# A change to a kernel

A Trainium2 kernel in Tile for eight cores. Each change is traced through the code before it is run; then its result is given, and at the end why.

## The inputs

From the reference program:

~~~python
kernel_name = 'mk_cond_resid_d2_seqx_r4_b4075b'
~~~

The reference program's inputs, by name, type and shape, before any split over the cores:

~~~text
x: bfloat16 [64, 64, 256]
cond_1024: bfloat16 [64, 256]
L0_cond_weight: bfloat16 [512, 512]
L0_cond_bias: bfloat16 [512]
L1_cond_gate_w: bfloat16 [768, 4]
L1_cond_gate_b: bfloat16 [4]
L1_cond_time_w: bfloat16 [256, 8]
L1_cond_time_b: bfloat16 [8]
L1_cond_ew1: bfloat16 [4, 256, 1024]
L1_cond_eb1: bfloat16 [4, 1024]
L1_cond_ew2: bfloat16 [4, 1024, 256]
L1_cond_eb2: bfloat16 [4, 256]
L1_cond_sw1: bfloat16 [256, 1024]
L1_cond_sb1: bfloat16 [1024]
L1_cond_sw2: bfloat16 [1024, 256]
L1_cond_sb2: bfloat16 [256]
~~~

## The kernel

This version passes the check below.

~~~python
import numpy as np
from contextlib import ExitStack
import concourse.bass as bass
from concourse import mybir
from concourse.libnrt import PhysicalAddress
from concourse.replica_groups import get_dma_mask_from_physical, logical_to_physical_core_id
BF = mybir.dt.bfloat16
F32 = mybir.dt.float32
ALU = mybir.AluOpType
ACT = mybir.ActivationFunctionType
ENG = mybir.EngineType
AX = mybir.AxisListType
TB = 8
T = 64
U = 256
E = 4
HEAD = 21
GROUPS = [(0, 8), (8, 21), (21, 32), (32, 42), (42, 50), (50, 57), (57, 64)]
WINDOW = 610.0
MM = 27.0
BLOCKS = [(0, 16), (16, 32), (32, 48), (48, 64)]
def live(g):
    t0, t1 = GROUPS[g]
    drop = (2,) if t1 <= HEAD else (1,) if t0 >= HEAD and t1 <= 2 * HEAD else ()
    return [e for e in (0, 1, 3, 2) if e not in drop]
def input_shard_spec():
    ax = ("core_a", "core_b", "hbm")
    return {"x": (ax, None, None), "cond_1024": (ax, None)}
def kernel(tc, ins, outs):
    nc = tc.nc
    out = outs[0]
    ng = len(GROUPS)
    with ExitStack() as es:
        cp = es.enter_context(tc.sbuf_pool(name="const", bufs=1))
        wk = es.enter_context(tc.sbuf_pool(name="work", bufs=2))
        x = ins["x"]
        xtok = cp.tile([128, 4, U], BF, name="xtok")
        w0 = cp.tile([128, 4, 512], BF, name="w0")
        w0d = ins["L0_cond_weight"][:, :].rearrange("(k p) n -> p k n", p=128)
        h0 = cp.tile([TB, U], BF, name="h0")
        brow = cp.tile([128, 512], BF, name="brow")
        rows = cp.tile([128, 128], BF, name="rows")
        def load_x(g, eng):
            eng.dma_start(out=xtok[:, g, :], in_=x[:, 16 * g:16 * g + 16, :].rearrange("b t u -> t b u"))
        nc.sync.dma_start(out=w0[:, 2:4, :], in_=w0d[:, 2:4, :])
        nc.scalar.dma_start(out=w0[:, 0:2, :], in_=w0d[:, 0:2, :])
        load_x(0, nc.sync)
        nc.scalar.dma_start(out=h0[:], in_=ins["cond_1024"][:, :])
        nc.vector.memset(brow[:], 0.0)
        nc.vector.memset(brow[0:1, 0:256], 1.0)
        nc.scalar.dma_start(out=brow[1:2, :], in_=ins["L0_cond_bias"][None, :])
        nc.scalar.preload_act_table_set("gelu_apprx_tanh_and_others")
        ident = cp.tile([128, 128], BF, name="ident")
        warm = cp.tile([128, 512], BF, name="warm")
        nc.gpsimd.memset(warm[:], 0.0)
        nc.gpsimd.memset(ident[:], 1.0)
        nc.gpsimd.affine_select(out=ident[:], in_=ident[:], compare_op=ALU.is_equal, fill=0.0, base=0,
                                pattern=[[-1, 128]], channel_multiplier=1)
        ones = cp.tile([128, 128], BF, name="ones")
        nc.gpsimd.memset(ones[:], 1.0)
        D0 = [[cp.tile([128, 8, 4], F32, name=f"d0_{q}{i}") for i in range(2)] for q in range(2)]
        for q in range(2):
            for i in range(2):
                nc.gpsimd.memset(D0[q][i][:, :, 0], 0.0)
                nc.gpsimd.memset(D0[q][i][:, :, 1], -1.0)
                nc.gpsimd.memset(D0[q][i][:, :, 3], 1.0)
        for g in range(1, 4):
            load_x(g, nc.sync)
        nc.vector.memset(rows[:], 0.0)
        nc.sync.dma_start(out=rows[0:32, :], in_=ins["L1_cond_eb1"][:, :].rearrange("e (c p) -> (e c) p", p=128))
        nc.sync.dma_start(out=rows[32:40, :], in_=ins["L1_cond_sb1"][:].rearrange("(c p) -> c p", p=128))
        nc.sync.dma_start(out=rows[40:48, :], in_=ins["L1_cond_eb2"][:, :].rearrange("e (c p) -> (e c) p", p=128))
        nc.sync.dma_start(out=rows[48:50, :], in_=ins["L1_cond_sb2"][:].rearrange("(c p) -> c p", p=128))
        w1 = [cp.tile([128, 2, 1024], BF, name=f"w1_{e}") for e in range(5)]
        w2 = [cp.tile([128, 8, U], BF, name=f"w2_{e}") for e in range(5)]
        for e in (4, 0, 1, 3, 2):
            a, b = (ins["L1_cond_sw1"][:, :], ins["L1_cond_sw2"][:, :]) if e == 4 else (ins["L1_cond_ew1"][e, :, :], ins["L1_cond_ew2"][e, :, :])
            nc.sync.dma_start(out=w1[e][:], in_=a.rearrange("(k p) n -> p k n", p=128))
            nc.sync.dma_start(out=w2[e][:], in_=b.rearrange("(k p) n -> p k n", p=128))
        rx = [cp.tile([64, 16, U], BF, name=f"rx{b}") for b in range(4)]
        for b in range(4):
            nc.sync.dma_start(out=rx[b][:], in_=warm[0:64, None, 0:U].to_broadcast([64, 16, U]))
        gw = cp.tile([128, 6, E], BF, name="gw")
        nc.gpsimd.dma_start(out=gw[:], in_=ins["L1_cond_gate_w"][:, :].rearrange("(a p) e -> p a e", p=128))
        tw = cp.tile([128, 2, 8], BF, name="tw")
        nc.gpsimd.dma_start(out=tw[:], in_=ins["L1_cond_time_w"][:, :].rearrange("(k p) e -> p k e", p=128))
        gb = cp.tile([TB, 12], BF, name="gb")
        nc.gpsimd.dma_start(out=gb[:, 0:4], in_=ins["L1_cond_gate_b"][None, :].broadcast_to([TB, 4]))
        nc.gpsimd.dma_start(out=gb[:, 4:12], in_=ins["L1_cond_time_b"][None, :].broadcast_to([TB, 8]))
        GT = cp.tile([128, 4, 2, E], BF, name="GT")
        gs = cp.tile([128, 6, E], F32, name="gs")
        nc.gpsimd.tensor_scalar(out=gs[:, 0:2, :], in0=gw[:, 0:2, :], scalar1=1.0 / 64, scalar2=None, op0=ALU.mult)
        nc.gpsimd.tensor_scalar(out=gs[:, 2:6, :], in0=gw[:, 2:6, :], scalar1=1.0 / 43, scalar2=None, op0=ALU.mult)
        nc.gpsimd.tensor_tensor(out=GT[:, 0], in0=gs[:, 0:2, :], in1=gs[:, 2:4, :], op=ALU.add)
        nc.gpsimd.tensor_tensor(out=GT[:, 1], in0=gs[:, 0:2, :], in1=gs[:, 4:6, :], op=ALU.add)
        nc.gpsimd.tensor_tensor(out=gs[:, 0:2, :], in0=gs[:, 0:2, :], in1=gs[:, 2:4, :], op=ALU.add)
        nc.gpsimd.tensor_tensor(out=GT[:, 2], in0=gs[:, 0:2, :], in1=gs[:, 4:6, :], op=ALU.add)
        nc.gpsimd.tensor_scalar(out=GT[:, 3], in0=GT[:, 2], scalar1=0.5, scalar2=None, op0=ALU.mult)
        xT = cp.tile([128, 2, T * TB], BF, name="xT")
        hT0 = cp.tile([128, 2, TB], BF, name="hT0")
        H0 = cp.tile([128, 2, TB], BF, name="H0")
        rowsT = cp.tile([128, 50], F32, name="rowsT")
        D1 = [cp.tile([128, 16, 4], F32, name=f"d1_{i}") for i in range(2)]
        hist = cp.tile([128, T, 16, 4], BF, name="hist")
        x1T = cp.tile([128, 2, T * TB], BF, name="x1T")
        base = cp.tile([128, 2, T * TB], BF, name="base")
        ysb = [cp.tile([128, 2, T * TB], BF, name=f"y{e}") for e in range(E)]
        prod = [cp.tile([128, 2, T * TB], BF, name=f"pr{e}") for e in range(E)]
        mine = [cp.tile([128, U], BF, name=f"mine{b}") for b in range(4)]
        S = cp.tile([128, 5, 16], BF, name="S")
        nc.gpsimd.memset(prod[2][:, :, 0:HEAD * TB], 0.0)
        nc.gpsimd.memset(prod[1][:, :, HEAD * TB:2 * HEAD * TB], 0.0)
        pR = es.enter_context(tc.psum_pool(name="pR", bufs=1))
        ps = es.enter_context(tc.psum_pool(name="ps", bufs=2))
        R = [[pR.tile([128, T, TB], F32, name=f"R{j}{q}") for q in range(2)] for j in range(2)]
        act_q, dve_q, pe_q = [], [], []
        clock = [0]
        held = {"l1": 0, "l2": 0, "hb": 0}
        def xpose(g, cut):
            p = ps.tile([128, 2, 128], BF, name="l2")
            held["l2"] += 1
            for k in range(2):
                nc.tensor.transpose(p[:, k, :], xtok[:, g, k * 128:(k + 1) * 128], ident[:])
            def copy(c0, c1):
                nc.vector.tensor_copy(xT[:, :, g * 128 + c0:g * 128 + c1], p[:, :, c0:c1])
                if c1 == 128:
                    held["l2"] -= 1
                    have[g] = clock[0]
            for c0, c1 in zip((0,) + cut, cut + (128,)):
                dve_q.append((200.0, lambda c0=c0, c1=c1: copy(c0, c1)))
        def pre(j, q, t0, t1, first):
            o = R[j][q][:, t0:t1, :]
            col = slice(j * 256 + q * 128, j * 256 + q * 128 + 128)
            res = []
            for i, (lhsT, rhs) in enumerate(((w0[:, 0, col], xT[:, 0, t0 * TB:t1 * TB]), (w0[:, 1, col], xT[:, 1, t0 * TB:t1 * TB]),
                                             (brow[:, col], ones[:, 0:(t1 - t0) * TB]))):
                res.append(((t1 - t0) * TB / 2.4 + 3, lambda: have.get(t0 // 16, 99) < clock[0],
                            lambda i=i, lhsT=lhsT, rhs=rhs: nc.tensor.matmul(o, lhsT=lhsT, rhs=rhs, start=first and i == 0, stop=False, skip_group_check=True)))
            return res
        have = {}
        always = lambda: True
        free = lambda slot: lambda: held[slot] < 2
        wp = ps.tile([128, 512], F32, name="l1")
        def keep_warm(n):
            for _ in range(n):
                nc.tensor.matmul(wp[:], lhsT=warm[:, 0:128], rhs=warm[:], start=True, stop=True)
        with tc.manual_schedule(engines={ENG.PE, ENG.DVE}):
            keep_warm(8)
            nc.vector.tensor_scalar(out=w0[:, 2:4, :], in0=w0[:, 2:4, :], scalar1=0.5, scalar2=None, op0=ALU.mult)
            xpose(0, (32,))
            p = ps.tile([128, 2, TB], BF, name="l2")
            for k in range(2):
                nc.tensor.transpose(p[:, k, :], h0[:, k * 128:(k + 1) * 128], ident[0:TB, 0:TB])
            dve_q.pop(0)[1]()
            nc.vector.tensor_scalar(out=H0[:], in0=p[:], scalar1=2.0, scalar2=None, op0=ALU.mult)
            nc.vector.tensor_copy(D1[0][:, :, 1:3], p[:].rearrange("p k b -> p (k b)")[:, :, None].to_broadcast([128, 16, 2]))
            dve_q.append((80.0, lambda: nc.vector.tensor_copy(hT0[:], p[:])))
            hflat = hT0[:].rearrange("p k b -> p (k b)")
            for q in range(2):
                for j in range(2):
                    for _, _, go in pre(j, q, 0, 4, True):
                        go()
        def ffn(g):
            t0, t1 = GROUPS[g]
            s = slice(t0 * TB, t1 * TB)
            n = (t1 - t0) * TB
            cpb = 4
            mm = n / 2.4 + 5.0
            blocks = [b for b, (u0, u1) in enumerate(BLOCKS) if u0 < t1 and t0 < u1]
            hs, p1, p2, done = {}, {}, {}, {}
            on_dve = lambda c: c < cpb and t1 < T
            def bias(e, c):
                def go():
                    if c % cpb and on_dve(c):
                        return
                    if c % cpb == 0:
                        held["l1"] += 1
                        p1[e] = ps.tile([128, cpb, n], F32, name="l1")
                    if c == 0:
                        hs[e] = wk.tile([128, 8, 104], BF, name="hs", bufs=4)
                        done[e] = []
                    if on_dve(c):
                        return
                    r0 = e * 8 + c
                    nc.tensor.matmul(p1[e][:, c % cpb:c % cpb + 2, :], lhsT=rows[:], rhs=ident[:, r0:r0 + 2, None].to_broadcast([128, 2, n]),
                                     start=(c % cpb == 0), stop=False, skip_group_check=True)
                return (0.0 if on_dve(c) else n / 1.2 + 4.0, free("l1") if c % cpb == 0 else always, go)
            def l1(e, c, k):
                def go():
                    nc.tensor.matmul(p1[e][:, c % cpb, :], lhsT=w1[e][:, k, c * 128:c * 128 + 128], rhs=x1T[:, k, s],
                                     start=(on_dve(c) and c % cpb == 0 and k == 0), stop=(k == 1), skip_group_check=True)
                    if c % cpb == cpb - 1 and k == 1:
                        pt = p1[e]
                        o = hs[e][:, c + 1 - cpb:c + 1, 0:n]
                        def gelu(src, slot):
                            held[slot] -= 1
                            nc.scalar.activation(out=o, in_=src, func=ACT.Gelu_apprx_tanh)
                            done[e].append(clock[0])
                        def add():
                            r0 = e * 8 + c + 1 - cpb
                            hb = wk.tile([128, cpb, 104], F32, name="hb", bufs=3)
                            held["l1"] -= 1
                            held["hb"] += 1
                            nc.vector.tensor_tensor(out=hb[:, :, 0:n], in0=pt[:], in1=rowsT[:, r0:r0 + cpb, None].to_broadcast([128, cpb, n]), op=ALU.add)
                            act_q.append((cpb * n / 1.2 + 52.0, lambda: gelu(hb[:, :, 0:n], "hb")))
                        if on_dve(c):
                            dve_q.append((cpb * n / 0.96 + 65.0, add))
                        else:
                            act_q.append((cpb * n / 1.2 + 52.0, lambda: gelu(pt[:], "l1")))
                return (mm, always, go)
            def l2(e, m, c):
                def ready():
                    return c > 0 or (len(done.get(e, ())) == 8 // cpb and done[e][-1] < clock[0] and (m == 1 or held["l2"] < 2))
                def go():
                    if m == 0 and c == 0:
                        held["l2"] += 1
                        p2[e] = ps.tile([128, 2, n], F32, name="l2")
                    pt = p2[e]
                    nc.tensor.matmul(pt[:, m, :], lhsT=w2[e][:, c, m * 128:m * 128 + 128], rhs=hs[e][:, c, 0:n], start=(c == 0), stop=(c == 7))
                    if m == 1 and c == 7:
                        def evac():
                            held["l2"] -= 1
                            for b in blocks:
                                todo[b] -= 1
                            if e == 4:
                                for k in range(2):
                                    nc.vector.scalar_tensor_tensor(out=base[:, k, s], in0=pt[:, k, :], scalar=rowsT[:, 48 + k:49 + k], in1=x1T[:, k, s],
                                                                   op0=ALU.add, op1=ALU.add)
                            else:
                                nc.vector.tensor_tensor(out=ysb[e][:, :, s], in0=pt[:], in1=rowsT[:, 40 + 2 * e:42 + 2 * e, None].to_broadcast([128, 2, n]), op=ALU.add)
                        dve_q.append(((2 * n if e == 4 else 2 * n) / 0.96 + (130.0 if e == 4 else 65.0), evac))
                return (mm, ready, go)
            order = [4] + live(g)
            res = []
            for i in range(len(order) + 1):
                if i < len(order):
                    for c0 in range(0, 8, cpb):
                        res += [bias(order[i], c) for c in range(c0, c0 + cpb, 2)]
                        res += [l1(order[i], c, k) for c in range(c0, c0 + cpb) for k in range(2)]
                if i > 0:
                    res += [l2(order[i - 1], m, c) for m in range(2) for c in range(8)]
            return res
        todo = [sum(1 + len(live(g)) for g, (t0, t1) in enumerate(GROUPS) if u0 < t1 and t0 < u1) for u0, u1 in BLOCKS]
        def run_pe(budget):
            while pe_q and budget >= 0.6 * pe_q[0][0] and pe_q[0][1]():
                cost, _, go = pe_q.pop(0)
                go()
                budget -= cost
            return budget
        def run_q(q, n_ready, budget):
            while q and n_ready > 0 and budget > 0:
                if q[0][0] > budget + 60:
                    break
                cost, go = q.pop(0)
                go()
                n_ready -= 1
                budget -= cost
        def x1_of(g):
            s = slice(*GROUPS[g])
            for k in range(2):
                v = lambda a: a[:, k, GROUPS[g][0] * TB:GROUPS[g][1] * TB].rearrange("p (t b) -> p t b", b=TB)
                nc.vector.scalar_tensor_tensor(out=v(x1T), in0=hist[:, s, k * TB:(k + 1) * TB, 3], scalar=0.5, in1=v(xT), op0=ALU.mult, op1=ALU.add)
        def region_sum(i, a, t0, t1):
            with nc.allow_low_precision(reason="fp32 sums, rounded once as matmul operands"):
                nc.vector.reduce_sum(S[:, i, :].rearrange("p (k b) -> p k b", b=TB), a[:, :, t0 * TB:t1 * TB].rearrange("p k (t b) -> p k b t", b=TB), axis=AX.X)
        def last_sum():
            with nc.allow_low_precision(reason="fp32 sums, rounded once as matmul operands"):
                nc.vector.reduce_sum(S[:, 4, :], hist[:, 57:62, :, 3].rearrange("p t j -> p j t"), axis=AX.X)
        smod = cp.tile([TB, 8], F32, name="smod")
        silu = cp.tile([128, 2, TB], BF, name="silu")
        th = cp.tile([128, 16], F32, name="th")
        def mod_act():
            nc.scalar.activation(out=th[:], in_=hflat, func=ACT.Tanh, scale=0.5)
        def mod_dve():
            nc.vector.tensor_scalar(out=th[:], in0=th[:], scalar1=0.5, scalar2=0.5, op0=ALU.mult, op1=ALU.add)
            nc.vector.tensor_tensor(out=silu[:].rearrange("p k b -> p (k b)"), in0=th[:], in1=hflat, op=ALU.mult)
        pm = []
        def mod_pe():
            held["l2"] += 1
            pm.append(ps.tile([TB, 8], F32, name="l2"))
            for k in range(2):
                nc.tensor.matmul(pm[0][:], lhsT=silu[:, k, :], rhs=tw[:, k, :], start=(k == 0), stop=(k == 1))
            def fin():
                held["l2"] -= 1
                nc.vector.tensor_tensor(out=smod[:], in0=pm[0][:], in1=gb[:, 4:12], op=ALU.add)
            g2 = cp.tile([TB, 4], F32, name="g2")
            dve_q.append((80.0, fin))
            dve_q.append((200.0, lambda: nc.vector.tensor_scalar(out=smod[:, 0:4], in0=smod[:, 0:4], scalar1=1.0, scalar2=None, op0=ALU.add)))
            dve_q.append((200.0, lambda: nc.vector.tensor_tensor(out=g2[:], in0=smod[:, 0:4], in1=gb[:, 0:4], op=ALU.mult)))
            dve_q.append((200.0, lambda: nc.vector.tensor_tensor(out=smod[:, 4:8], in0=smod[:, 4:8], in1=g2[:], op=ALU.add)))
        def rows_pe():
            held["l2"] += 1
            pr = ps.tile([128, 128], BF, name="l2")
            nc.tensor.transpose(pr[:], rows[:], ident[:])
            def fin():
                held["l2"] -= 1
                nc.vector.tensor_copy(rowsT[:], pr[:, 0:50])
            dve_q.append((110.0, fin))
        pz = []
        def gate_mm(r, k, lhsT, first=False, last=False):
            if not pz:
                held["l2"] += 1
                pz.append(ps.tile([TB, E], F32, name="l2"))
            nc.tensor.matmul(pz[0][:], lhsT=lhsT, rhs=GT[:, r, k, :], start=first, stop=last, skip_group_check=True)
        def gate_early():
            res = []
            for i, r in enumerate((0, 1, 2, 2, 3)):
                for k in range(2):
                    first = i == 0 and k == 0
                    res.append((MM, free("l2") if first else always, lambda r=r, k=k, i=i, first=first: gate_mm(r, k, S[:, i, k * TB:(k + 1) * TB], first=first)))
            return res
        def gate_late(t):
            for k in range(2):
                gate_mm(3, k, hist[:, t, k * TB:(k + 1) * TB, 3], last=(t == T - 1 and k == 1))
        gend = {t1: g for g, (t0, t1) in enumerate(GROUPS)}
        gend = {t1: g for g, (t0, t1) in enumerate(GROUPS)}
        with tc.manual_schedule(engines={ENG.PE, ENG.Activation, ENG.DVE}):
            for t in range(T):
                clock[0] = t
                par = t % 2
                for k in range(2):
                    rhs = H0[:, k, :] if t == 0 else hist[:, t - 1, k * TB:(k + 1) * TB, 3]
                    for q in range(2):
                        for j in range(2):
                            col = j * 256 + q * 128
                            nc.tensor.matmul(R[j][q][:, t, :], lhsT=w0[:, 2 + k, col:col + 128], rhs=rhs,
                                             start=False, stop=True, skip_group_check=True)
                for q in range(2):
                    nc.scalar.activation(out=D0[q][par][:, :, 2], in_=R[0][q][:, t, :], func=ACT.Tanh, scale=0.5)
                    nc.scalar.activation(out=D1[par][:, q * TB:(q + 1) * TB, 0:4:3].rearrange("p i j -> p j i"),
                                         in_=R[1][q][:, t, None, :].to_broadcast([128, 2, TB]), func=ACT.Tanh)
                for q in range(2):
                    nc.vector.tensor_tensor_scan(out=hist[:, t, q * TB:(q + 1) * TB, :].rearrange("p i j -> p (i j)"),
                                                 data0=D0[q][par][:].rearrange("p i j -> p (i j)"),
                                                 data1=D1[par][:, q * TB:(q + 1) * TB, :].rearrange("p i j -> p (i j)"),
                                                 initial=0.0, op0=ALU.mult, op1=ALU.add)
                if t + 1 < T:
                    nc.vector.tensor_scalar(out=D1[1 - par][:, :, 1:3], in0=hist[:, t, :, 3:4].to_broadcast([128, 16, 2]), scalar1=0.5, scalar2=None,
                                            op0=ALU.mult)
                if t == 0:
                    for g in range(4):
                        if g < 3:
                            pe_q.append((110.0, free("l2"), lambda g=g: xpose(g + 1, ())))
                        for q in range(2):
                            for j in range(2):
                                pe_q += pre(j, q, max(4, 16 * g), 16 * g + 16, False)
                if t == 1:
                    act_q.append((100, mod_act))
                if t == 2:
                    dve_q.append((150.0, mod_dve))
                if t == 4:
                    pe_q.insert(0, (2 * MM, free("l2"), mod_pe))
                if t == 6:
                    pe_q.append((56.0, free("l2"), rows_pe))
                for i, at, a, t0, t1 in ((0, 22, x1T, 0, 21), (1, 43, x1T, 21, 42), (3, 51, xT, 57, 64), (2, 58, x1T, 42, 57)):
                    if t == at:
                        dve_q.append((61.0 + 16 * (t1 - t0), lambda i=i, a=a, t0=t0, t1=t1: region_sum(i, a, t0, t1)))
                if t == 61:
                    dve_q.insert(0, (160.0, last_sum))
                na, nd = len(act_q), len(dve_q)
                if t == 62:
                    pe_q[0:0] = gate_early()
                if t == 63:
                    pe_q.insert(0, (2 * MM, always, lambda: gate_late(62)))
                left = run_pe(WINDOW if t >= 8 else 330.0)
                if t < 8 and left > 200:
                    keep_warm(1)
                run_q(act_q, na, 500.0)
                left = 540.0
                if t + 1 in gend:
                    g = gend[t + 1]
                    x1_of(g)
                    left -= 130.0 + 2 * TB * (GROUPS[g][1] - GROUPS[g][0])
                    pe_q += ffn(g)
                run_q(dve_q, nd, left)
        print("left over PE ns", sum(i[0] for i in pe_q), len(dve_q), len(act_q))
        wv = cp.tile([128, E, TB], BF, name="wv")
        def gate_ops():
            V = nc.vector
            til = lambda n, sh: cp.tile(sh, F32, name=n)
            z, d, q, den, pr, rank = (til(n, [TB, E]) for n in ("z", "d", "q", "den", "pr", "rank"))
            m, s2, gt, both = til("m", [TB, 1]), til("s2", [TB, 1]), til("gt", [TB, E, E]), til("both", [TB, 2 * E])
            wd = cp.tile([TB, E, TB], BF, name="wd")
            cmp = []
            for e in range(E):
                if e > 0:
                    cmp.append(lambda e=e: V.tensor_scalar(out=gt[:, e, 0:e], in0=z[:, 0:e], scalar1=z[:, e:e + 1], scalar2=None, op0=ALU.is_ge))
                cmp.append(lambda e=e: V.tensor_scalar(out=gt[:, e, e:E], in0=z[:, e:E], scalar1=z[:, e:e + 1], scalar2=None, op0=ALU.is_gt))
            def spread():
                pw = ps.tile([128, E, TB], F32, name="l2")
                nc.tensor.matmul(pw[:], lhsT=ones[0:TB, 0:128], rhs=wd[:], start=True, stop=True)
                V.tensor_copy(wv[:], pw[:])
            return [
                lambda: V.tensor_tensor(out=z[:], in0=pz[0][:], in1=smod[:, 0:4], op=ALU.mult),
                lambda: V.tensor_tensor(out=z[:], in0=z[:], in1=smod[:, 4:8], op=ALU.add),
                lambda: V.reduce_max(m[:], z[:], axis=AX.X),
                cmp[0],
                lambda: V.tensor_scalar(out=d[:], in0=z[:], scalar1=m[:, 0:1], scalar2=None, op0=ALU.subtract),
                lambda: nc.scalar.activation(out=q[:], in_=d[:], func=ACT.Tanh, scale=0.5),
            ] + cmp[1:] + [
                lambda: V.reduce_sum(rank[:], gt[:], axis=AX.X),
                lambda: V.tensor_scalar(out=den[:], in0=q[:], scalar1=-1.0, scalar2=1.0, op0=ALU.mult, op1=ALU.add),
                lambda: V.reciprocal(den[:], den[:]),
                lambda: V.scalar_tensor_tensor(out=pr[:], in0=q[:], scalar=1.0, in1=den[:], op0=ALU.add, op1=ALU.mult),
                lambda: V.scalar_tensor_tensor(out=both[:, 0:E], in0=rank[:], scalar=1.5, in1=pr[:], op0=ALU.is_lt, op1=ALU.mult),
                lambda: V.tensor_scalar(out=both[:, E:2 * E], in0=pr[:], scalar1=1e-8, scalar2=None, op0=ALU.mult),
                lambda: V.reduce_sum(s2[:], both[:], axis=AX.X),
                lambda: V.reciprocal(s2[:], s2[:]),
                lambda: V.scalar_tensor_tensor(out=wd[:], in0=both[:, 0:E, None].to_broadcast([TB, E, TB]), scalar=s2[:, 0:1],
                                               in1=ident[0:TB, None, 0:TB].to_broadcast([TB, E, TB]), op0=ALU.mult, op1=ALU.mult),
                spread,
            ]
        regions = {0: [(0, 512)], 1: [(0, 168), (336, 512)], 2: [(168, 512)], 3: [(0, 512)]}
        def products(b):
            for e in range(E):
                for lo, hi in regions[e]:
                    lo, hi = max(lo, b * 128), min(hi, b * 128 + 128)
                    if lo < hi:
                        nt = (hi - lo) // TB
                        v = lambda a: a[:, :, lo:hi].rearrange("p k (t b) -> p k t b", b=TB)
                        nc.vector.tensor_tensor(out=v(prod[e]), in0=v(ysb[e]), in1=wv[:, e, None, None, :].to_broadcast([128, 2, nt, TB]), op=ALU.mult)
        def combine(b):
            po = ps.tile([128, U], F32, name="l2")
            terms = [base] + prod
            for k in range(2):
                for i, a in enumerate(terms):
                    lhsT = a[:, k, b * 128:(b + 1) * 128]
                    nc.tensor.matmul(po[:, k * 128:(k + 1) * 128], lhsT=lhsT, rhs=ident[:], start=(i == 0), stop=(i == len(terms) - 1))
            nc.scalar.copy(mine[b][:], po[:])
        with tc.manual_schedule(engines={ENG.PE, ENG.Activation, ENG.DVE}):
            gate_late(T - 1)
            if dve_q:
                dve_q.pop(0)[1]()
            ops = gate_ops()
            nxt, ready, step, made = 0, 0, 0, {}
            while nxt < 4:
                clock[0] += 1
                step += 1
                na, nd = len(act_q), len(dve_q)
                if made.get(nxt, 999) < step:
                    combine(nxt)
                    nxt += 1
                run_pe(600.0)
                for _ in range((2, 3, 5, 5, 3, 3)[step - 1] if step <= 6 else 99):
                    if ops:
                        ops.pop(0)()
                if not ops and ready < 4 and todo[ready] == 0:
                    products(ready)
                    made[ready] = step
                    ready += 1
                for _ in range(na):
                    act_q.pop(0)[1]()
                for _ in range(min(nd, 1 if ops else 3)):
                    dve_q.pop(0)[1]()
        with tc.collective(replica_groups=[list(range(8))], shared_outs=[r[:] for r in rx], sems=4) as cc:
            for arm in tc.SwitchCoreId([ENG.Pool], n=128):
                rank = arm.logical % 8
                route = {}
                root = PhysicalAddress.from_phys(logical_to_physical_core_id(arm.logical - rank))
                if rank:
                    mask = get_dma_mask_from_physical(arm.pa.phys, root.phys)
                    engines = [i for i in range(16) if mask >> i & 1]
                    for b in range(4):
                        moves = []
                        for j, i in enumerate(engines):
                            moves.append(bass.RemoteDMATransfer(
                                pieces=[([bass.Src(mine[b][8 * t:8 * t + 8, :])],
                                         [bass.Dst(rx[b][8 * rank:8 * rank + 8, t, :], rid=arm.pa.rid, pnc=root.pnc, write_sem=cc.sems[b].sem)])
                                        for t in range(j, 16, len(engines))], dma_engine_mask=1 << i))
                        cc.remote_dma_fused(moves)
                else:
                    cc.wait_entry_barrier(synchronizes=[r[:] for r in rx])
                    n = sum(get_dma_mask_from_physical(logical_to_physical_core_id(arm.logical + r), root.phys).bit_count() for r in range(1, 8))
                    for b in range(4):
                        cc.wait_inc(cc.sems[b], n, acquire=[rx[b][:]])
        for b in range(4):
            ts = slice(16 * b, 16 * b + 16)
            nc.sync.dma_start(out=out[0:8, ts, :].rearrange("b t u -> t b u"), in_=mine[b][:])
            nc.sync.dma_start(out=out[8:64, ts, :], in_=rx[b][8:64, :, :])
~~~

## The check

Each version is built for the chip and then run in the instruction-level simulator with its race detector on. The run must end, and the outputs must be finite and agree with the reference within bounds. A version can fail by a data race, a semaphore race, a deadlock, NaN or inf, wrong values, a read of memory that it has not written, or a refusal by the build. The simulator fills memory that was never written with NaN and refuses most reads of bytes that still belong to an earlier tile. Tile gives a tile its slot at its first write; tiles of one tag take their slots in the order in which the code first writes them, while other ready work may be reordered; a deadlock over slots is found when the kernel is built.

## Change 1, to the kernel above

~~~diff
--- before.py
+++ after.py
@@ -15,9 +15,11 @@
 U = 256
 E = 4
 HEAD = 21
-GROUPS = [(0, 8), (8, 21), (21, 32), (32, 42), (42, 50), (50, 57), (57, 64)]
+GROUPS = [(0, 6), (6, 13), (13, 21), (21, 32), (32, 42), (42, 50), (50, 57), (57, 64)]
 WINDOW = 610.0
 MM = 27.0
+W1 = {4: 2, 0: 6, 1: 9, 3: 13, 2: 17}
+W2 = {4: 4, 0: 8, 1: 11, 3: 15, 2: 19}
 BLOCKS = [(0, 16), (16, 32), (32, 48), (48, 64)]
 def live(g):
     t0, t1 = GROUPS[g]
@@ -67,10 +69,6 @@
         for g in range(1, 4):
             load_x(g, nc.sync)
         nc.vector.memset(rows[:], 0.0)
-        nc.sync.dma_start(out=rows[0:32, :], in_=ins["L1_cond_eb1"][:, :].rearrange("e (c p) -> (e c) p", p=128))
-        nc.sync.dma_start(out=rows[32:40, :], in_=ins["L1_cond_sb1"][:].rearrange("(c p) -> c p", p=128))
-        nc.sync.dma_start(out=rows[40:48, :], in_=ins["L1_cond_eb2"][:, :].rearrange("e (c p) -> (e c) p", p=128))
-        nc.sync.dma_start(out=rows[48:50, :], in_=ins["L1_cond_sb2"][:].rearrange("(c p) -> c p", p=128))
         w1 = [cp.tile([128, 2, 1024], BF, name=f"w1_{e}") for e in range(5)]
         w2 = [cp.tile([128, 8, U], BF, name=f"w2_{e}") for e in range(5)]
         for e in (4, 0, 1, 3, 2):
@@ -80,6 +78,10 @@
         rx = [cp.tile([64, 16, U], BF, name=f"rx{b}") for b in range(4)]
         for b in range(4):
             nc.sync.dma_start(out=rx[b][:], in_=warm[0:64, None, 0:U].to_broadcast([64, 16, U]))
+        nc.gpsimd.dma_start(out=rows[0:32, :], in_=ins["L1_cond_eb1"][:, :].rearrange("e (c p) -> (e c) p", p=128))
+        nc.gpsimd.dma_start(out=rows[32:40, :], in_=ins["L1_cond_sb1"][:].rearrange("(c p) -> c p", p=128))
+        nc.gpsimd.dma_start(out=rows[40:48, :], in_=ins["L1_cond_eb2"][:, :].rearrange("e (c p) -> (e c) p", p=128))
+        nc.gpsimd.dma_start(out=rows[48:50, :], in_=ins["L1_cond_sb2"][:].rearrange("(c p) -> c p", p=128))
         gw = cp.tile([128, 6, E], BF, name="gw")
         nc.gpsimd.dma_start(out=gw[:], in_=ins["L1_cond_gate_w"][:, :].rearrange("(a p) e -> p a e", p=128))
         tw = cp.tile([128, 2, 8], BF, name="tw")
@@ -113,7 +115,7 @@
         pR = es.enter_context(tc.psum_pool(name="pR", bufs=1))
         ps = es.enter_context(tc.psum_pool(name="ps", bufs=2))
         R = [[pR.tile([128, T, TB], F32, name=f"R{j}{q}") for q in range(2)] for j in range(2)]
-        act_q, dve_q, pe_q = [], [], []
+        act_q, dve_q, pe_q, pre_q = [], [], [], []
         clock = [0]
         held = {"l1": 0, "l2": 0, "hb": 0}
         def xpose(g, cut):
@@ -140,17 +142,18 @@
         have = {}
         always = lambda: True
         free = lambda slot: lambda: held[slot] < 2
-        wp = ps.tile([128, 512], F32, name="l1")
         def keep_warm(n):
             for _ in range(n):
+                wp = ps.tile([128, 512], F32, name="l1")
                 nc.tensor.matmul(wp[:], lhsT=warm[:, 0:128], rhs=warm[:], start=True, stop=True)
         with tc.manual_schedule(engines={ENG.PE, ENG.DVE}):
             keep_warm(8)
             nc.vector.tensor_scalar(out=w0[:, 2:4, :], in0=w0[:, 2:4, :], scalar1=0.5, scalar2=None, op0=ALU.mult)
-            xpose(0, (32,))
+            xpose(0, (64,))
             p = ps.tile([128, 2, TB], BF, name="l2")
             for k in range(2):
                 nc.tensor.transpose(p[:, k, :], h0[:, k * 128:(k + 1) * 128], ident[0:TB, 0:TB])
+            keep_warm(1)
             dve_q.pop(0)[1]()
             nc.vector.tensor_scalar(out=H0[:], in0=p[:], scalar1=2.0, scalar2=None, op0=ALU.mult)
             nc.vector.tensor_copy(D1[0][:, :, 1:3], p[:].rearrange("p k b -> p (k b)")[:, :, None].to_broadcast([128, 16, 2]))
@@ -158,8 +161,9 @@
             hflat = hT0[:].rearrange("p k b -> p (k b)")
             for q in range(2):
                 for j in range(2):
-                    for _, _, go in pre(j, q, 0, 4, True):
+                    for _, _, go in pre(j, q, 0, 8, True):
                         go()
+            keep_warm(1)
         def ffn(g):
             t0, t1 = GROUPS[g]
             s = slice(t0 * TB, t1 * TB)
@@ -168,27 +172,28 @@
             mm = n / 2.4 + 5.0
             blocks = [b for b, (u0, u1) in enumerate(BLOCKS) if u0 < t1 and t0 < u1]
             hs, p1, p2, done = {}, {}, {}, {}
-            on_dve = lambda c: c < cpb and t1 < T
+            by_dve = {}
+            on_dve = lambda e, c: by_dve.get((e, c // cpb))
             def bias(e, c):
                 def go():
-                    if c % cpb and on_dve(c):
-                        return
+                    if c % cpb == 0:
+                        by_dve[e, c // cpb] = n <= 72 and not dve_q and clock[0] < T - 2
                     if c % cpb == 0:
                         held["l1"] += 1
                         p1[e] = ps.tile([128, cpb, n], F32, name="l1")
                     if c == 0:
                         hs[e] = wk.tile([128, 8, 104], BF, name="hs", bufs=4)
                         done[e] = []
-                    if on_dve(c):
+                    if on_dve(e, c):
                         return
                     r0 = e * 8 + c
                     nc.tensor.matmul(p1[e][:, c % cpb:c % cpb + 2, :], lhsT=rows[:], rhs=ident[:, r0:r0 + 2, None].to_broadcast([128, 2, n]),
                                      start=(c % cpb == 0), stop=False, skip_group_check=True)
-                return (0.0 if on_dve(c) else n / 1.2 + 4.0, free("l1") if c % cpb == 0 else always, go)
+                return (n / 1.2 + 4.0, lambda: c % cpb or (held["l1"] < 2 and clock[0] >= W1[e]), go)
             def l1(e, c, k):
                 def go():
                     nc.tensor.matmul(p1[e][:, c % cpb, :], lhsT=w1[e][:, k, c * 128:c * 128 + 128], rhs=x1T[:, k, s],
-                                     start=(on_dve(c) and c % cpb == 0 and k == 0), stop=(k == 1), skip_group_check=True)
+                                     start=(on_dve(e, c) and c % cpb == 0 and k == 0), stop=(k == 1), skip_group_check=True)
                     if c % cpb == cpb - 1 and k == 1:
                         pt = p1[e]
                         o = hs[e][:, c + 1 - cpb:c + 1, 0:n]
@@ -203,14 +208,14 @@
                             held["hb"] += 1
                             nc.vector.tensor_tensor(out=hb[:, :, 0:n], in0=pt[:], in1=rowsT[:, r0:r0 + cpb, None].to_broadcast([128, cpb, n]), op=ALU.add)
                             act_q.append((cpb * n / 1.2 + 52.0, lambda: gelu(hb[:, :, 0:n], "hb")))
-                        if on_dve(c):
+                        if on_dve(e, c):
                             dve_q.append((cpb * n / 0.96 + 65.0, add))
                         else:
                             act_q.append((cpb * n / 1.2 + 52.0, lambda: gelu(pt[:], "l1")))
                 return (mm, always, go)
             def l2(e, m, c):
                 def ready():
-                    return c > 0 or (len(done.get(e, ())) == 8 // cpb and done[e][-1] < clock[0] and (m == 1 or held["l2"] < 2))
+                    return c > 0 or (clock[0] >= W2[e] and len(done.get(e, ())) == 8 // cpb and done[e][-1] < clock[0] and (m == 1 or held["l2"] < 2))
                 def go():
                     if m == 0 and c == 0:
                         held["l2"] += 1
@@ -314,7 +319,7 @@
                 gate_mm(3, k, hist[:, t, k * TB:(k + 1) * TB, 3], last=(t == T - 1 and k == 1))
         gend = {t1: g for g, (t0, t1) in enumerate(GROUPS)}
         gend = {t1: g for g, (t0, t1) in enumerate(GROUPS)}
-        with tc.manual_schedule(engines={ENG.PE, ENG.Activation, ENG.DVE}):
+        with tc.manual_schedule(engines={ENG.PE, ENG.Activation, ENG.DVE, ENG.Pool}):
             for t in range(T):
                 clock[0] = t
                 par = t % 2
@@ -335,15 +340,15 @@
                                                  data1=D1[par][:, q * TB:(q + 1) * TB, :].rearrange("p i j -> p (i j)"),
                                                  initial=0.0, op0=ALU.mult, op1=ALU.add)
                 if t + 1 < T:
-                    nc.vector.tensor_scalar(out=D1[1 - par][:, :, 1:3], in0=hist[:, t, :, 3:4].to_broadcast([128, 16, 2]), scalar1=0.5, scalar2=None,
+                    nc.gpsimd.tensor_scalar(out=D1[1 - par][:, :, 1:3], in0=hist[:, t, :, 3:4].to_broadcast([128, 16, 2]), scalar1=0.5, scalar2=None,
                                             op0=ALU.mult)
                 if t == 0:
                     for g in range(4):
-                        if g < 3:
-                            pe_q.append((110.0, free("l2"), lambda g=g: xpose(g + 1, ())))
                         for q in range(2):
                             for j in range(2):
-                                pe_q += pre(j, q, max(4, 16 * g), 16 * g + 16, False)
+                                pre_q += pre(j, q, max(8, 16 * g), 16 * g + 16, False)
+                if t < 3:
+                    pe_q.append((110.0, free("l2"), lambda g=t: xpose(g + 1, ())))
                 if t == 1:
                     act_q.append((100, mod_act))
                 if t == 2:
@@ -362,9 +367,14 @@
                     pe_q[0:0] = gate_early()
                 if t == 63:
                     pe_q.insert(0, (2 * MM, always, lambda: gate_late(62)))
-                left = run_pe(WINDOW if t >= 8 else 330.0)
-                if t < 8 and left > 200:
+                npre = 0
+                while npre < min(3, len(pre_q)) and pre_q[npre][1]():
+                    npre += 1
+                left = run_pe(WINDOW - 57.0 * npre)
+                if left > 250 and not held["l1"]:
                     keep_warm(1)
+                for _ in range(npre):
+                    pre_q.pop(0)[2]()
                 run_q(act_q, na, 500.0)
                 left = 540.0
                 if t + 1 in gend:
~~~

### Trace

1. The diff, hunk by hunk.
- Constants: `GROUPS` goes from 7 to 8 groups, starting `(0, 6), (6, 13), (13, 21)`; clock thresholds `W1` and `W2` are added.
- Load section: the four DMAs into `rows` move from `nc.sync` to `nc.gpsimd`, after the `rx` fills.
- Queues: a separate `pre_q` is added.
- `keep_warm`: a fresh `wp` of tag `l1` on each trip.
- Prologue: `xpose(0, (64,))`, `pre(j, q, 0, 8, True)`, two more `keep_warm(1)`.
- `ffn`: the choice between a DVE bias and a PE bias becomes dynamic, `by_dve`; `W1` and `W2` gate `bias` and `l2`.
- Main loop: the Pool engine is put under manual order, and the write of `D1[1 - par][:, :, 1:3]` moves to `nc.gpsimd`.
- Main loop: the three later `xpose` calls come one per step, the `pre` work drains from `pre_q` three per step, and the PE budget and the `keep_warm` condition change.

2. PSUM space. `R` is four tiles of 64*8*4 = 2048 bytes, four banks. `l1` and `l2` take two banks each. The total is 8 of 8 banks, unchanged. The new `wp` is 2048 bytes under the existing tag `l1`, so it fits the slot.

3. Can the repeated `wp` tiles block the PE? In the prologue only matmuls touch them, so each slot is released by an earlier PE instruction. In the loop the guard is `not held["l1"]`, meaning the reader of each earlier `l1` tile has already been emitted: `gelu` or `add` decrements the count as it is emitted. The PE may wait for such a reader, which depends only on older PE work. Closed by the guard.

4. Prologue columns. `xpose(0, (64,))` queues copies of columns 0:64 and 64:128. `dve_q.pop(0)[1]()` emits the first, and `pre(j, q, 0, 8, True)` reads columns 0:64 of `xT`. The extents agree. `start=first and i == 0` clears the bank's bits once for each `R[j][q]`, and every later write to that bank uses `start=False`. The Trainium skill's PSUM page says a matmul without the first flag overwrites where the bit is clear, so tokens 8 and up start correctly.

5. Does `pre_q` keep up? Each (group, q, j) contributes three matmuls, 48 in all. At t=0 `have` lacks key 0, so `npre` is 0; then `run_q` emits the 64:128 copy and sets `have[0] = 0`. At t=1..4 three a step finish tokens 8 to 15, needed at t=8. Group 1 runs at t=5..8 (needed at 16), group 2 at 9..12, group 3 at 13..16 (needed at 48). The transposes are queued at t=0, 1 and 2, so `have` is set in time. Closed.

6. `D1` on Pool. `D1` and `hist` are SBUF tiles, so the operands are legal for GpSimd. The scan of step t reads `D1[par]`, while Pool writes `D1[1 - par]` from `hist[:, t, :, 3:4]`. The next scan and the older reader are ordinary tile dependencies, for which Tile makes the waits. `par` at t+1 equals `1 - par`, so the buffer is the right one.

7. `hb` has three buffers. Does the dynamic choice exceed them? `by_dve` requires `not dve_q`, and the `add` is queued before the next half's choice is made, so about one `add` per step arises. For n=72 a `gelu` costs 4*72/1.2+52 = 292, which fits the 500 budget of a step, while the PE needs more than one step's budget per half with its share of `l2`. No backlog of four forms on these figures.

8. `rows` through Pool's queue. The memset of `rows` precedes the four DMAs, which write rows 0:50; the readers are `rows_pe` and the bias matmuls, ordered by tile dependencies. The data arrive later but under the same name. No fault here.

9. Now the smaller first group against `rowsT`. The only writer of `rowsT` is `nc.vector.tensor_copy(rowsT[:], pr[:, 0:50])`, in `fin` of `rows_pe`. The readers are `add` and `evac`. Where does `rows_pe` enter the queue? The unchanged line is `if t == 6: pe_q.append((56.0, free("l2"), rows_pe))`, an append at the tail. Where does `ffn(0)` enter? `if t + 1 in gend`, with `gend[6] = 0`, gives t=5, and `pe_q += ffn(g)` runs at the end of that step. Before the change the first group ended at 8, so `ffn(0)` entered at t=7, after `rows_pe`. Now the whole of `ffn(0)` is ahead of it.

10. Could `rows_pe` still overtake? `run_pe` pops only `pe_q[0]` and stops when the head is not ready. The inserts at position 0 are `mod_pe` at t=4 and the gate items at 62 and 63. So `rows_pe` waits for every item of `ffn(0)`, whose order is `[4, 0, 1, 3]`, including expert 3 with `W1[3] = 13` and `W2[3] = 15`. It cannot be emitted before t=15.

11. Trips by hand. At t=4 `mod_pe` queues four DVE items (80, 200, 200, 200). At t=5, `left` = 540 - 130 - 96 = 314, which emits two; two remain. At t=6 `bias(4, 0)` finds `dve_q` non-empty, so `by_dve` is False and the PE bias from `rows` is used; `rowsT` is not read yet. The PE budget is 610 - 171 = 439: the first half costs 88+200 = 288, and the second half's bias and two l1 matmuls follow. The two DVE items drain at t=6.

12. At t=7 the second half of expert 4 finishes, and `held["l1"]` of 2 stops `bias(0, 0)`; one `gelu` is then emitted. At t=8 `bias(0, 0)` finds n = 48, an empty `dve_q` and clock 8, so `by_dve` becomes True. Its `add`, which reads `rowsT[:, 0:4]`, is queued and emitted about t=9. Fin is not emitted until t=15 at the earliest.

13. Does the finding depend on that dynamic choice? No. `l2(4, 1, 7)` queues `evac`, which reads `rowsT[:, 48 + k:49 + k]`, and for the other experts `rowsT[:, 40 + 2 * e:...]`. `l2` of experts 4, 0 and 1 precedes expert 3's last items in `pe_q`, all ahead of `rows_pe`. DVE is under manual schedule, so these reads stand before the write on the same engine. No dependency can make a later write feed an earlier read.

14. Weighing. PSUM space, `pre_q`, the Pool write and the `l1` slots close. The one fault is certain on every schedule: `rowsT` is read by the DVE for group 0 before its single write, because `ffn(0)` now enters at t=5 and `rows_pe` at t=6 behind it. The tile has no contents at that read, so the forecast is a refused read of unwritten memory.

Verdict before the run: it reads memory that it has not written, or goes out of bounds (chance of passing: 3 in 100).

### Result

The version read memory that it had not written, or went out of bounds.

~~~text
concourse.bass_interp.WorkerFailure: Worker process crashed during simulation: 1 (exit code 1), 2 (exit code 1), 3 (exit code 1), 4 (exit code 1), 5 (exit code 1), 6 (exit code 1), 7 (exit code 1), 8 (exit code 1)
Worker 1 raised RuntimeError: Attempt to read data for sbuf tensor rowsT_191 (id: 40) accessed memory that's uninitialized
(The other workers' errors are in this exception's `raised`, and on stderr.)
~~~

## Trying a fix

Step 9 found this fault: the uninitialized `rowsT_191` in worker 1's message is `rowsT`, read for group 0 before `fin` writes it. The repair must queue `rows_pe` ahead of `ffn(0)`. Moving its append to t=5 does that, since `pe_q += ffn(g)` ends that step.

~~~diff
--- before.py
+++ after.py
@@ -356,5 +356,5 @@
                 if t == 4:
                     pe_q.insert(0, (2 * MM, free("l2"), mod_pe))
-                if t == 6:
+                if t == 5:
                     pe_q.append((56.0, free("l2"), rows_pe))
                 for i, at, a, t0, t1 in ((0, 22, x1T, 0, 21), (1, 43, x1T, 21, 42), (3, 51, xT, 57, 64), (2, 58, x1T, 42, 57)):
~~~

At t=5 `held["l2"]` is 1, from `mod_pe`, so `rows_pe` runs and its `fin` stands fifth in `dve_q`. Two items leave at t=5 and the last three, costing 510 of 540, at t=6. Every `add` and `evac` is queued later behind `fin`. The second `l2` holder is released at t=6, before any `l2` matmul needs it. The remaining risk is a hidden fault late in the loop, in the gate's slot or the mixed `l1` releases; by count neither arises. Chance of passing: 84 in 100.

The patched version passed the check.

The pass confirms, in the simulator, that `rowsT` is written before group 0 reads it; the patched version was not run on a chip. The patch cures the fault and adds no other order: it keeps the whole change and gives up only one step of slack for the `rows` DMAs before the first read of `rows`. By the same count, inserting `rows_pe` at the head of `pe_q` at t=6 should also serve; that was not run. No run tested the change's other hunks alone.

## Why change 1 failed

In unrolled Tile code, a read gets its data only from writes that the code emits before it, and a later write cannot feed an earlier read. Here DVE is also under `tc.manual_schedule`, so it keeps the emitted order; without it, the read would still not depend on the later write. In the passing kernel the first group ended at 8, so `ffn(0)` entered at t=7, after `rows_pe`. A chip would be harmed too (not run): the code makes group 0 add whatever bytes SBUF held as biases.

The trace in hindsight. Steps 9 and 10 decided it, and step 12's trips recount correctly.

Step 7 is false where "the PE needs more than one step's budget per half with its share of `l2`". For n=56 a half costs 101 + 227, plus 227 of `l2`, about 555 of 610 once `pre_q` is empty. Its closure of `hb` therefore did not follow.

The patched version differs from the failing one in one line, so its pass settles, in the simulator and for its own slightly different queue order, the doubts about `hb`, the `l1` slots, `pre_q` and the Pool write. Step 14's second report, NaN, did not occur.

To carry over. When a change makes consumers enter a head-only queue at an earlier step, check every producer still appended at a fixed step number: it must be queued, and its copy emitted, before the first consumer is.
